# A change to a kernel

A Trainium2 kernel in Tile. Each change is traced through the code before it is run; then its result is given, and at the end why.

## The inputs

From the reference program:

~~~python
kernel_name = 'mk_gnn_preln_d1_gnn_r8_fca230'
_drawn_inputs = setup_inputs
def setup_inputs(seed: int=0):
    np.random.seed(seed)
    _w = jnp.asarray
    def _rec_inputs():
        import jax
        import jax.numpy as jnp
        _gk = jax.random.key(seed)
        x = -0.000202 + 1 * jax.random.normal(jax.random.fold_in(_gk, 1), (6250, 64), jnp.float32)
        _s = jax.random.randint(jax.random.fold_in(_gk, 2), (100000,), 0, 6250, jnp.int32)
        _d = jax.random.randint(jax.random.fold_in(_gk, 3), (100000,), 0, 6250, jnp.int32)
        _loop = jnp.arange(6250, dtype=jnp.int32)
        src = jnp.concatenate([_s, _d, _loop])
        dst = jnp.concatenate([_d, _s, _loop])
        _o = jnp.argsort(dst, stable=True)
        src = src[_o]
        dst = dst[_o]
        edge_attr_64 = -5.16925e-05 + 1.00005 * jax.random.normal(jax.random.fold_in(_gk, 11), (206250, 64), jnp.float32)
        return (x, src, dst, edge_attr_64)
    x, src, dst, edge_attr_64 = _rec_inputs()
    def _L0_gnn_setup():
        import jax, jax.numpy as jnp
        import numpy as np
        N_NODES = 12500
        N_EDGES = 200000
        D = 64
        key = jax.random.key(seed)
        ks = jax.random.split(key, 7)
        x = jax.random.normal(ks[0], (N_NODES, D), dtype=jnp.float32)
        edge_index = jax.random.randint(ks[1], (2, N_EDGES), 0, N_NODES, dtype=jnp.int64)
        edge_attr = jax.random.normal(ks[2], (N_EDGES, D), dtype=jnp.float32)
        s = 1.0 / np.sqrt(D)
        W1 = jax.random.normal(ks[3], (D, D), dtype=jnp.float32) * s
        b1 = jnp.zeros((D,), dtype=jnp.float32)
        W2 = jax.random.normal(ks[4], (D, D), dtype=jnp.float32) * s
        b2 = jnp.zeros((D,), dtype=jnp.float32)
        return {'x': x, 'edge_index': edge_index, 'edge_attr': edge_attr, 'W1': W1, 'b1': b1, 'W2': W2, 'b2': b2}
    _L0_gnn_all = _L0_gnn_setup()
    _L0_gnn_in = {k: v for k, v in _L0_gnn_all.items() if k in ('W1', 'b1', 'W2', 'b2')}
    del _L0_gnn_all
    return {'x': x, 'src': src, 'dst': dst, 'edge_attr_64': edge_attr_64, 'L0_gnn_W1': _L0_gnn_in['W1'], 'L0_gnn_b1': _L0_gnn_in['b1'], 'L0_gnn_W2': _L0_gnn_in['W2'], 'L0_gnn_b2': _L0_gnn_in['b2']}
def setup_inputs(seed=0):
    import zlib
    import numpy as np
    out = dict(_drawn_inputs(seed))
    spreads = {'L0_gnn_b1': (0.0, 0.8), 'L0_gnn_b2': (0.0, 0.8)}
    factors = {}
    for name, (base, spread) in spreads.items():
        noise = np.random.default_rng([zlib.crc32(name.encode()), seed]).standard_normal(out[name].shape)
        drawn = base * np.exp(spread * noise) if base else spread * noise
        out[name] = jnp.asarray(drawn.astype(out[name].dtype))
    for name, factor in factors.items():
        out[name] = (out[name] * factor).astype(out[name].dtype)
    return out
~~~

## The kernel

This version passes the check below. Parts that the changes do not touch are left out, as marked.

~~~python
from contextlib import ExitStack
import concourse.bass as bass
import concourse.tile as tile
from concourse import mybir
from concourse.bass import ds
from concourse.masks import make_identity
from concourse._compat import with_exitstack
F32 = mybir.dt.float32
I32 = mybir.dt.int32
I16 = mybir.dt.int16
BF16 = mybir.dt.bfloat16
F16 = mybir.dt.float16
AF = mybir.ActivationFunctionType
ALU = mybir.AluOpType
AX = mybir.AxisListType
DVE = mybir.EngineType.DVE
N, E, D = 6250, 206250, 64
P = 128
G = 6
GE = P * G
NG = E // GE
TE = E - NG * GE
TP, TG = 71, 6
assert TP * TG == TE
TJ = 3
TD = TJ * P - (TE - P)
C = NG * G
CT = TJ + 1
CP = C + G
W = 32
WB = 512
R = 4
NB = N // (P * R)
TN = N - NB * P * R
EPS = 1e-5
AB = 4
RV = 2
H = 3
PP, RR = 128, 49
NP = PP * RR
assert (PP - 1) * RR < N <= NP
LASTR = N - (PP - 1) * RR
PARTS, BB = 24, 2
S = 32
J = P // S
assert PARTS * BB == RR - 1 and PP == P and PARTS % J == 0
Q = PARTS * S // P
XH = 25
CUTS = [0, 13, 25, 37, 49]
assert CUTS[-1] == RR and XH in CUTS
RAW = 3
F0 = 5
SETS = 3
RG = 2 * SETS
HEAD = 2 * RG - 1
assert (NG + 1 - F0) % HEAD == 0 and SETS == 3
GROUPS = []
for g in range(F0, NG + 1, HEAD):
    GROUPS += [(g, g + 1), (g + 2,), (g + 3, g + 4), (g + 5, g + 6), (g + 7, g + 8), (g + 9, g + 10)]
KS = len(GROUPS)
KD = KS // 2
WHOLE = [gs[0] for gs in GROUPS if len(gs) == 1]
NCH = KS // SETS
CC = SETS * 2 * H
BIAS, STEP, AMONG = 4096, 512, 1024
QW = Q // 2
PLACED = [0, 2, 6, 22, 38, NCH]
RING, AHEAD, EAS = 11, 9, 4
UP, FINE = 2.0 ** 12, 2.0 ** 11
HALF_LAST = 2.0 ** -24 * (1 + 2.0 ** -9)
NUDGE, ODD = 0.12 * 2.0 ** -12, 0.35 * 2.0 ** -12
CHECKS = [NG // 4, NG // 2, 3 * NG // 4, NG - 12]
READY = [min(NG, -(-E * P * R * (c + 1) // (N * GE)) + 1) for c in range(NB)]
# ... lines 74 to 88 left out
):
    nc = tc.nc
    ctx.enter_context(tc.manual_schedule())
    const = ctx.enter_context(tc.tile_pool(name="const", bufs=1))
    work = ctx.enter_context(tc.tile_pool(name="work", bufs=2))
    rank = ctx.enter_context(tc.tile_pool(name="rank", bufs=2))
    dram = ctx.enter_context(tc.tile_pool(name="dram", bufs=1, space=bass.MemoryType.DRAM))
    psum = ctx.enter_context(tc.tile_pool(name="psum", bufs=2, space=bass.MemoryType.PSUM))
    src_sb = const.tile([P, CP], I32, name="src_sb")
    dst_sb = const.tile([P, CP], I32, name="dst_sb")
    FIRST = (F0 + HEAD) * G
    nc.sync.dma_start(out=src_sb[:, :FIRST], in_=src_main[:, :FIRST])
    ln_stack = ExitStack()
    lnp = ln_stack.enter_context(tc.tile_pool(name="ln", bufs=2))
    assert (PP - 1) * RR + XH <= N
    xs = [lnp.tile([PP, n, D], F32, name=f"x{i}", bufs=1) for i, n in enumerate((XH, RR - XH))]
    def x_rows(r, n):
        i = r // XH
        return xs[i][:, r - i * XH:r - i * XH + n]
    eps_sb = const.tile([P, 1], F32, name="eps_sb")
    nc.vector.memset(eps_sb, EPS)
    def x_load(eng, p0, p1, r0, r1, n0):
        i = r0 // XH
        eng.dma_start(out=xs[i][p0:p1, r0 - i * XH:r1 - i * XH].rearrange("p r d -> p (r d)"),
                      in_=bass.AP(tensor=x.tensor, offset=x.offset + n0 * D,
                                  ap=[[RR * D, p1 - p0], [1, (r1 - r0) * D]]))
# ... lines 115 to 122 left out
    warm = const.tile([P, 1], F32, name="warm")
    nc.scalar.activation(warm, eps_sb, AF.Sqrt)
    def tail_load(t_sb, tail):
        flat = tail.rearrange("p j -> (p j)")
        nc.sync.dma_start(out=t_sb[:, CP - CT:CP - 1], in_=flat[:TJ * P].rearrange("(p j) -> p j", j=TJ))
        nc.sync.dma_start(out=t_sb[:, CP - 1:], in_=flat[TE - P:].rearrange("(p j) -> p j", j=1))
    nc.vector.memset(src_sb[:, C:CP - CT], 0.0)
    nc.vector.memset(dst_sb[:, C:CP - CT], 0.0)
    w1_sb = const.tile([P, D], F32, name="w1_sb")
    w2_sb = const.tile([P, D], F32, name="w2_sb")
    b1_sb = const.tile([P, 1], F32, name="b1_sb")
    b2_sb = const.tile([P, D], F32, name="b2_sb")
    ident = lnp.tile([P, P], F32, name="ident", bufs=1)
    make_identity(nc, ident)
    slots = const.tile([P, W], F32, name="slots")
    nc.gpsimd.iota(slots, pattern=[[1, W]], base=1, channel_multiplier=0,
                   allow_small_or_imprecise_dtypes=True)
    ones = const.tile([P, P], F32, name="ones")
    nc.vector.memset(ones, 1.0)
    from0 = const.tile([P, S, H], F16, name="from0")
    nc.gpsimd.iota(from0, pattern=[[1, S], [0, H]], base=AMONG, channel_multiplier=0, allow_small_or_imprecise_dtypes=True)
    ident_b = const.tile([P, P], BF16, name="ident_b")
    nc.vector.tensor_copy(ident_b, ident)
    from_b = const.tile([P, PARTS, H], F16, name="from_b")
    nc.gpsimd.iota(from_b, pattern=[[1, PARTS], [0, H]], base=BIAS // STEP, channel_multiplier=0,
                   allow_small_or_imprecise_dtypes=True)
    ident_h = const.tile([P, P], F16, name="ident_h")
    nc.vector.tensor_copy(ident_h, ident)
    ones_b = const.tile([P, P], F16, name="ones_b")
    nc.vector.memset(ones_b, 1.0)
    ahead_h = const.tile([P, P], F16, name="ahead_h")
    nc.vector.tensor_scalar_mul(ahead_h, ident, float(AMONG))
    weigh_high = const.tile([P, P], F16, name="weigh_high")
    weigh_sign = const.tile([P, P], F16, name="weigh_sign")
    weigh_last = const.tile([P, P], F16, name="weigh_last")
    for t, by in ((weigh_high, FINE), (weigh_sign, 2 * FINE), (weigh_last, -FINE * HALF_LAST)):
        nc.vector.tensor_scalar_mul(t, ident, by)
    upper = const.tile([P, P], F16, name="upper")
    nc.gpsimd.affine_select(out=upper, in_=ones_b, compare_op=ALU.is_gt, fill=0.0, base=0,
                            pattern=[[1, P]], channel_multiplier=-1)
    ids = const.tile([P, Q], F32, name="ids")
# ... lines 164 to 166 left out
    quarter = const.tile([P, 1], F32, name="quarter")
    for j in range(J):
        nc.vector.memset(quarter[j * S:(j + 1) * S], float(j))
    nodes_of = const.tile([P, BB + 1], F32, name="nodes_of")
    nc.gpsimd.iota(nodes_of, pattern=[[PP, BB + 1]], base=1, channel_multiplier=1, allow_small_or_imprecise_dtypes=True)
    hp = const.tile([PP, RR, 2, D], F16, name="hp")
    h_rows = dram.tile([NP, D], F32, name="h_rows")
    z = const.tile([P, N + W], F32, name="z")
    zero = const.tile([P, 1], F32, name="zero")
    nc.vector.memset(zero, 0.0)
    nc.vector.memset(z[:D, N:], 0.0)
    eas = [const.tile([P, 2, G, D], F32, name=f"ea{i}") for i in range(EAS)]
    xgs = [const.tile([P, 2, H, D], F32, name=f"xg{i}") for i in range(RING)]
    RAWS = (F0 + 1) // 2
    set_of = {g: (k, i) for k, gs in enumerate(GROUPS) for i, g in enumerate(gs)}
    set_of.update((g, (g // 2 - RAWS, g % 2)) for g in range(F0))
    def ring(ts, g):
        k, i = set_of[g]
        return ts[(k + RAWS) % len(ts)][:, i]
    raws = {}
    def rows_of(g):
        if g >= F0:
            return ring(xgs, g)
        if g not in raws:
            raws[g] = lnp.tile([P, G, D], F32, name="xr", bufs=F0)
        return raws[g]
    def attr_load(ea, g):
        if g < NG:
            nc.sync.dma_start(out=ea.rearrange("p j d -> p (j d)"),
                              in_=edge_attr[g * GE:(g + 1) * GE, :].rearrange("(p j) d -> p (j d)", j=G))
        else:
            nc.sync.dma_start(out=ea[:, G - CT:G - 1].rearrange("p j d -> p (j d)"),
                              in_=edge_attr[C * P:(C + TJ) * P, :].rearrange("(p j) d -> p (j d)", j=TJ))
            nc.sync.dma_start(out=ea[:, G - 1, :], in_=edge_attr[E - P:, :])
    beats, paces = [], []
    beat = mybir.DependencyInfo(mybir.DependencyClass.Sync, mybir.DependencyReason.ANTI)
    def gather(xg, idx, n, rows, behind=()):
        for j in range(n):
            it = nc.gpsimd.indirect_dma_start(
                out=xg[:, j, :], out_offset=None, in_=rows[:, :],
                in_offset=bass.IndirectOffsetOnAxis(ap=idx[:, j:j + 1], axis=0))
            if j >= n - len(behind):
                tc.add_manual_dep(it.ins, behind[j - n + len(behind)].ins.name, beat, reason="pace")
    def first_col(g):
        return 0 if g < NG else G - CT
    def pool_cols(g):
        return G if g < F0 else 0 if g in WHOLE else G - H
    def fetch(g, behind=()):
        lo, hi = first_col(g), pool_cols(g)
        if hi:
            gather(rows_of(g)[:, lo:], src_sb[:, g * G + lo:g * G + hi], hi - lo, x if g < RAW else h_rows, behind[lo:])
    def load(g, behind=()):
        attr_load(ring(eas, g), g)
        fetch(g, behind)
    def attr_set(k):
        gs = GROUPS[k]
        if len(gs) == 2 and gs[1] < NG:
            g = gs[0]
            nc.sync.dma_start(out=eas[(k + RAWS) % EAS].rearrange("p g j d -> p g (j d)"),
                              in_=edge_attr[g * GE:(g + 2) * GE, :].rearrange("(g p j) d -> p g (j d)", g=2, j=G))
        else:
            for g in gs:
                attr_load(ring(eas, g), g)
    pending = [(g, j) for k in range(AHEAD, KS) for g in GROUPS[k] for j in range(first_col(g), pool_cols(g))]
    assert all(5 * (set_of[g][0] - RING + 1) <= n for n, (g, j) in enumerate(pending))
    def fetch_next(behind):
        if pending:
            g, j = pending.pop(0)
            gather(rows_of(g)[:, j:], src_sb[:, g * G + j:], 1, h_rows, [behind])
    for g in range(RAW):
# ... lines 237 to 239 left out
    part = const.tile([P, NCH, CC], F16, name="part")
    node = const.tile([P, NCH, CC], F16, name="node")
    assert PARTS <= S
    assert 3 * CC * max(to - c for c, to in zip(PLACED, PLACED[1:])) <= 2 * WB
    def in_all(t, n):
        return t[:, :n].unsqueeze(1).to_broadcast([P, RG, n, H])
    def over(t, n):
        return t.rearrange("p (g j) -> p g j", j=H).unsqueeze(2).to_broadcast([P, RG, n, H])
    def stretches(t_sb, c0, c1):
        g0 = F0 + c0 // 2 * HEAD
        t = t_sb[:, g0 * G:(g0 + (c1 - c0) // 2 * HEAD) * G].rearrange("p (e g j) -> p e g j", g=HEAD, j=G)
        return ((t[:, :, :2, G - H:], 0, slice(0, 2)),
                (t[:, :, 2:3].rearrange("p e o (g j) -> p e (o g) j", j=H), 0, slice(2, 4)),
                (t[:, :, 3:RG - 1, G - H:], 0, slice(4, RG)),
                (t[:, :, RG - 1:, G - H:], 1, slice(0, RG)))
    def places(c0, c1):
        n = c1 - c0
        held = [work.tile([P, WB], F32, name="ow").bitcast(I16) for _ in range(2)]
        def at(i):
            return held[i // 3][:, i % 3 * n * CC:][:, :n * CC].rearrange("p (c s) -> p c s", s=CC)
        own, off, row, second, third = at(0), at(1), at(3), at(4), at(5).bitcast(F16)
        for src, w, gs in stretches(src_sb, c0, c1):
            nc.vector.tensor_copy(own.rearrange("p c s -> p (c s)")
                                  .rearrange("p (e w g j) -> p e w g j", w=2, g=RG, j=H)[:, :, w, gs], src)
            yield
        nc.vector.tensor_scalar(row, own, 1.0 / RR, 0.5 / RR + 0.5, op0=ALU.mult, op1=ALU.add)
        yield
        nc.vector.scalar_tensor_tensor(off, row, float(-RR), own, op0=ALU.mult, op1=ALU.add)
        yield
        it = nc.vector.tensor_scalar(second, off, 1.0 / PARTS, (RR + 0.5) / PARTS - 0.5, op0=ALU.mult, op1=ALU.add)
        if c0 == 2:
            paces.append(it)
        yield
        nc.vector.scalar_tensor_tensor(node[:, c0:c1], second, float(PP), row, op0=ALU.mult, op1=ALU.add)
        yield
        nc.vector.tensor_scalar(third, second, float(BB), quarter[:, 0:1], op0=ALU.is_equal, op1=ALU.mult)
        yield
        nc.vector.scalar_tensor_tensor(off, second, float(-PARTS), off, op0=ALU.mult, op1=ALU.add)
        yield
        it = nc.vector.scalar_tensor_tensor(part[:, c0:c1], off, float(RR + BIAS // STEP), third, op0=ALU.add, op1=ALU.add)
        if c0 == 2:
            paces.append(it)
    spot_rows = dram.tile([NCH * CC, P], BF16, name="spot_rows")
    made = {}
    ats, marks, holds, ranks, spot_i = {}, {}, {}, {}, {}
    def rank_at(c):
        ats[c] = rank.tile([P, RG, PARTS, H], F16, name="at")
        nc.vector.tensor_tensor(ats[c], over(part[:, c], PARTS), in_all(from_b, PARTS), ALU.is_equal)
    def rank_count(c):
        ps = psum.tile([P, RG, PARTS, H], F32, name="rows", bufs=1)
        at = ats[c]
        nc.tensor.matmul(ps, upper, at, start=True, stop=False)
        nc.tensor.matmul(ps, ahead_h, at, start=False, stop=False)
        for d in range(1, H):
            last = nc.tensor.matmul(ps[:, :, :, d:], ones_b, at[:, :, :, :H - d], start=False, stop=(d == H - 1))
        if c < 3:
            beats.append(last)
        made[c] = ps
    def rank_of(c):
        ranks[c] = rank.tile([P, CC], F16, name="rank_of")
        with nc.allow_low_precision("a rank and AMONG make a whole number below 2048"):
            nc.vector.tensor_reduce(ranks[c].rearrange("p (g j) -> p g j", j=H),
                                    made.pop(c).rearrange("p g m j -> p g j m"), AX.X, ALU.max)
        yield
        spot_i[c] = rank.tile([P, CC], I16, name="spot_i")
        it = nc.vector.scalar_tensor_tensor(spot_i[c], part[:, c], float(STEP), ranks[c], op0=ALU.mult, op1=ALU.add)
        if c == 0:
            paces.append(it)
    mark_rows = [const.tile([P, RG, S, H], F16, name=f"marks{i}") for i in range(2)]
    for t in mark_rows:
        nc.vector.memset(t, 0.0)
    def rank_marks(c):
        marks[c] = mark_rows[c % 2]
        nc.vector.tensor_tensor(marks[c][:, :, :PARTS], ats.pop(c), over(node[:, c], PARTS), ALU.mult)
    def rank_holds(c):
        holds[c] = rank.tile([P, RG, S, H], F16, name="holds", bufs=1)
        it = nc.vector.tensor_tensor(holds[c], over(ranks[c], S), in_all(from0, S), ALU.is_equal)
        if c == 0:
            paces.append(it)
    def rank_fits(c):
        rk = ranks.pop(c).rearrange("p (g j) -> p g j", j=H)
        pieces = ((0, 2, G - H), (2, 4, 0), (4, RG, G - H)) if c % 2 == 0 else ((0, RG, G - H),)
        for u, to, c0 in pieces:
            g = GROUPS[c * SETS + u // 2][0]
            if c0:
                mine = slot[:, g * G:(g + to - u) * G].rearrange("p (g j) -> p g j", j=G)[:, :, c0:]
            else:
                mine = slot[:, g * G:(g + 1) * G].rearrange("p (g j) -> p g j", j=H)
            nc.vector.scalar_tensor_tensor(mine, rk[:, u:to], float(AMONG + S), mine, op0=ALU.is_lt, op1=ALU.mult)
            yield
    def rank_turn(c):
        turned = psum.tile([CC, P], BF16, name="rows", bufs=1)
        nc.tensor.transpose(turned, spot_i.pop(c).bitcast(BF16), ident_b)
        made[c] = turned
    def rank_turned(c):
        turned = made.pop(c)
        sp = rank.tile([CC, P], BF16, name="sp")
        nc.scalar.copy(sp, turned)
        nc.sync.dma_start(out=spot_rows[c * CC:(c + 1) * CC, :], in_=sp)
    lines = {}
    def source(c):
        n = RG // 2
        ps = psum.tile([n * S, 2, n * S], F32, name="rows", bufs=1)
        mk, oh = marks.pop(c), holds.pop(c)
        for u in range(2):
            for t in range(H):
                row = lambda a: a[:, u * n:(u + 1) * n, :, t].rearrange("p g s -> p (g s)")
                last = nc.tensor.matmul(ps[:, u], row(mk), row(oh), start=(t == 0), stop=(t == H - 1))
        if c < 2:
            beats.append(last)
        made[c] = ps
    def sourced(c):
        ps, n = made.pop(c), RG // 2
        col = rank.tile([PARTS, RG * S], I16, name="source")
        for i in range(n):
            nc.scalar.copy(col.rearrange("m (u i s) -> m u i s", u=2, s=S)[:, :, i],
                           ps[i * S:i * S + PARTS, :, i * S:(i + 1) * S])
        e, odd = divmod(c, 2)
        if not odd:
            lines[e] = dram.tile([SETS, PARTS, 4 * S], I16, name="source_row", bufs=3)
        u = odd * RG
        for to in (4, 6) if not odd else (8, 12):
            d, v, n = u // 4, u % 4 * S, (to - u) * S
            nc.sync.dma_start(out=lines[e][d, :, v:v + n], in_=col[:, (u - odd * RG) * S:][:, :n])
            u = to
    half_banks = [psum.tile([P, 512], F32, name=f"half{i}", bufs=1) for i in range(3)]
    pick_banks = [psum.tile([P, 2, 512], F32, name=f"pick{i}", bufs=1) for i in range(2)]
# ... lines 367 to 369 left out
    def next_turn():
        turns_made[0] += 1
        return turns[turns_made[0] % 4]
    def ln_head(r, n):
        xv = x_rows(r, n)
        s = lnp.tile([PP, n], F32, name="ln_s")
        nc.vector.tensor_reduce(s, xv, AX.X, ALU.add)
        nc.vector.tensor_scalar_mul(s, s, 1.0 / D)
        nc.vector.tensor_tensor(xv, xv, s.unsqueeze(2).to_broadcast([PP, n, D]), ALU.subtract)
        sq = lnp.tile([PP, n, D], F32, name="ln_sq")
        nc.scalar.activation(sq, xv, AF.Square)
        return r, n, sq
    def ln_var(r, n, sq):
        v = lnp.tile([PP, n], F32, name="ln_v")
        nc.vector.tensor_reduce(v, sq, AX.X, ALU.add)
        nc.scalar.activation(v, v, AF.Sqrt, bias=eps_sb[:PP], scale=1.0 / D)
        return r, n, v
    def ln_rows(r, n, v):
        h = x_rows(r, n)
        nc.vector.reciprocal(v, v)
        nc.vector.tensor_scalar_mul(v, v, UP)
        nc.vector.scalar_tensor_tensor(h, h, 0.0, v.unsqueeze(2).to_broadcast([PP, n, D]),
                                       op0=ALU.max, op1=ALU.mult)
        nc.sync.dma_start(
            out=h_rows.rearrange("(p r) d -> p r d", r=RR)[:, r:r + n].rearrange("p r d -> p (r d)"),
            in_=h.rearrange("p r d -> p (r d)"),
        )
        return r, n, h
    turned_rows = []
    def ln_turn(r, m, h):
        for i in range(0, m, 4):
            n = min(4, m - i)
            pt = next_turn()[:D].rearrange("d (u p) -> d u p", u=4)
            for u in range(n):
                nc.tensor.transpose(pt[:, u, :], h[:, i + u, :], ident[:PP, :PP])
            turned_rows.append((pt, r + i, n))
    def ln_turned():
        zv = z[:D, :NP].rearrange("d (p r) -> d p r", r=RR)
        for pt, r, n in turned_rows:
            nc.scalar.activation(zv[:, :, r:r + n], pt[:, :n].rearrange("d u p -> d p u"), AF.Copy, scale=1.0 / UP)
        turned_rows.clear()
    def ln_parts(r, m, h):
        hi, lo = hp[:, r:r + m, 0], hp[:, r:r + m, 1]
        rest = lnp.tile([PP, m, D], F32, name="rest")
        sign = lnp.tile([PP, m, D], F16, name="sign")
        nc.scalar.copy(hi, h)
        nc.scalar.mul(rest, h, FINE)
        yield
        nc.vector.scalar_tensor_tensor(rest, hi, -FINE, rest, op0=ALU.mult, op1=ALU.add)
        nc.vector.scalar_tensor_tensor(lo, hi, NUDGE, rest, op0=ALU.mult, op1=ALU.add)
        yield
        nc.vector.tensor_tensor(rest, lo, rest, ALU.subtract)
        nc.vector.scalar_tensor_tensor(sign, hi, ODD, rest, op0=ALU.mult, op1=ALU.is_lt)
        yield
        nc.vector.tensor_scalar(sign, sign, -2.0, 1.0, op0=ALU.mult, op1=ALU.add)
        nc.vector.tensor_tensor(hi, hi, sign, ALU.mult)
    def add_attr(y, xg, ea):
        nc.vector.scalar_tensor_tensor(y, xg, 1.0 / UP, ea, op0=ALU.mult, op1=ALU.add)
    def combine(xg, ea, n):
        add_attr(xg[:, :n], xg[:, :n], ea[:, :n])
        nc.scalar.activation(ea[:, :n], xg[:, :n], AF.Relu)
        return ea
    left = const.tile([P, CP], I16, name="left")
    flag = const.tile([1, 1], I32, name="flag")
    most = const.tile([P, len(CHECKS)], F32, name="most")
    def find_left(i):
        lo = CHECKS[i - 1] * G if i else 0
        hi = CHECKS[i] * G if i + 1 < len(CHECKS) else CP
        lf, sl = left[:, lo:hi], slot[:, lo:hi]
        nc.vector.tensor_scalar(lf, sl, 1.0, None, op0=ALU.is_lt)
        yield
        nc.vector.scalar_tensor_tensor(lf, sl, float(W), lf, op0=ALU.is_gt, op1=ALU.add)
        yield
        nc.vector.scalar_tensor_tensor(lf, dst_sb[:, lo:hi], 1.0, lf, op0=ALU.add, op1=ALU.mult)
        if hi == CP:
            nc.vector.memset(left[:TD, CP - 1:], 0.0)
        yield
        nc.vector.tensor_reduce(most[:, i:i + 1], lf, AX.X, ALU.max)
        yield
        if hi < CP:
            return
        done = const.tile([1, NG + 1], F32, name="done")
        for c in range(-1, NB):
            to = READY[c + 1] + 1 if c + 1 < NB else NG + 1
            fr = READY[c] + 1 if c >= 0 else 0
            if fr < to:
                nc.vector.memset(done[:, fr:to], float(P * R * (c + 1)))
        nc.vector.tensor_tensor(done, base, done, ALU.is_lt)
        yield
        late = const.tile([1, 1], F32, name="late")
        nc.vector.tensor_reduce(late, done, AX.X, ALU.max)
        nc.vector.tensor_reduce(most[:, :1], most, AX.X, ALU.max)
        pf = psum.tile([P, R * D], F32, name="rows", bufs=1)
        nc.tensor.matmul(pf[0:1, 0:1], most[:, :1], ones[:, 0:1], start=True, stop=True)
        nc.vector.tensor_tensor(flag, late, pf[0:1, 0:1], ALU.add)
    starts = {}
    def starts_for(g):
        if 0 <= g <= NG and g not in starts:
            g -= g % RV
            n = min(RV, NG + 1 - g)
            _, vals = nc.values_load_multi_w_load_instructions(
                dst_sb[0:1, g * G:(g + n - 1) * G + 1:G], engines=(DVE,), min_val=0, max_val=N - 1,
                skip_runtime_bounds_check_because="dst holds numbers of nodes")
            for k, v in enumerate(vals):
                starts[g + k] = v
    backs, sources, spots, found, picked, halves = {}, {}, {}, {}, {}, [0]
    def source_load(d):
        sources[d] = rank.tile([P, PARTS * 4 * S], I16, name="sources", bufs=1)
        nc.sync.dma_start(out=sources[d], in_=lines[d // SETS][d % SETS].rearrange("(o m) s -> o (m s)", o=1)
                          .to_broadcast([P, PARTS * 4 * S]))
    def spot_load(d):
        spots[d] = rank.tile([P, 4 * H * P], BF16, name="spots", bufs=1)
        nc.sync.dma_start(out=spots[d], in_=spot_rows[d * 4 * H:(d + 1) * 4 * H, :]
                          .rearrange("(o t) s -> o (t s)", o=1).to_broadcast([P, 4 * H * P]))
    def find(d):
        found[d] = hot.tile([P, PARTS * BB + J, 4, S], F16, name="found")
        nc.vector.tensor_scalar(found[d][:, BB * PARTS:].rearrange("p m u s -> p (m u s)"),
                                sources[d][:, :J * 4 * S], nodes_of[:, BB:], None, op0=ALU.is_equal)
        yield
        for b in range(BB):
            for m in (0, PARTS // 2):
                nc.vector.tensor_scalar(
                    found[d][:, b * PARTS + m:b * PARTS + m + PARTS // 2].rearrange("p m u s -> p (m u s)"),
                    sources[d][:, m * 4 * S:(m + PARTS // 2) * 4 * S], nodes_of[:, b:b + 1], None, op0=ALU.is_equal)
                yield
        sources.pop(d)
    def back(d):
        backs[d] = hot.tile([P, QW, 2, 4 * H, P], F16, name="backs")
        for q in range(QW):
            for w in range(2):
                nc.vector.tensor_scalar(backs[d][:, q, w].rearrange("p t s -> p (t s)"), spots[d].bitcast(I16),
                                        ids[:, w * QW + q:w * QW + q + 1], None, op0=ALU.is_equal)
                yield
        spots.pop(d)
    across, turned = {}, {}
    def next_half():
        halves[0] += 1
        return half_banks[halves[0] % 3]
    def across_of(d, q):
        ps = next_half()
        if q == 0:
            nc.tensor.matmul(ps, hp[:, RR - 1].rearrange("p t d -> p (t d)"),
                             found[d][:, BB * PARTS:].rearrange("p m u s -> p (m u s)"), start=True, stop=False)
        for j in range(J):
            m = q * J + j
            for b in range(BB):
                last = nc.tensor.matmul(ps[:, j * P:(j + 1) * P], hp[:, b * PARTS + m].rearrange("p t d -> p (t d)"),
                                        found[d][:, b * PARTS + m].rearrange("p u s -> p (u s)"),
                                        start=(b == 0 and q > 0), stop=(b == BB - 1 and (q > 0 or j == J - 1)))
        beats.append(last)
        across[d, q] = hot.tile([P, 4, J, S], F16, name="across", bufs=3)
        nc.scalar.copy(across[d, q].rearrange("p u j s -> p j u s"), ps.rearrange("p (j u s) -> p j u s", j=J, u=4))
    def turn_of(d, q):
        ps, ac = next_half(), across.pop((d, q))
        for u in range(4):
            last = nc.tensor.matmul(ps[:, u * P:(u + 1) * P], ac[:, u].rearrange("p j s -> p (j s)"), ident_h,
                                    start=True, stop=True)
        turned[d, q] = ps
        return last
    def turn_out(d, q):
        if q == 0:
            picked[d] = hot.tile([P, Q, 4, 2 * D], F16, name="picked")
        nc.scalar.copy(picked[d][:, q].rearrange("p u d -> p (u d)"), turned.pop((d, q)))
    def pick(k, i, t):
        d, u = k // 2, k % 2 * 2 + i
        ps = pick_banks[k % 2][:, i, :2 * H * D].rearrange("p (w t d) -> p w t d", w=2, t=H)
        for q in range(Q):
            it = nc.tensor.matmul(ps[:, :, t], backs[d][:, q % QW, q // QW, u * H + t, :],
                                  picked[d][:, q, u].rearrange("p (w d) -> p w d", w=2), start=(q == 0), stop=(q == Q - 1))
            if (u * H + t) % 2 == q // QW and q % QW == QW - 1 and (u * H + t) % (2 * H) < 2 * H - 1:
                fetch_next(it)
    def norm_edges(xg):
        s = work.tile([P, G], F32, name="raw_s")
# ... lines 543 to 546 left out
        sq = lnp.tile([P, G, D], F32, name="raw_sq")
        nc.scalar.activation(sq, xg, AF.Square)
        fill()
        v = work.tile([P, G], F32, name="raw_v")
        paces.append(nc.vector.tensor_reduce(v, sq, AX.X, ALU.add))
        nc.scalar.activation(v, v, AF.Sqrt, bias=eps_sb, scale=1.0 / D)
        fill()
        nc.vector.reciprocal(v, v)
        it = nc.vector.scalar_tensor_tensor(xg, xg, 0.0, v.unsqueeze(2).to_broadcast([P, G, D]),
                                       op0=ALU.max, op1=ALU.mult)
        paces.append(it)
    aggs, hots, msgs = {}, {}, {}
    def sum_into_z(g):
        at = starts[g]
        nc.vector.tensor_tensor(z[:, ds(at, W)], z[:, ds(at, W)], aggs.pop(g), ALU.add)
    def one_hot(gs):
        n = len(gs) * G
        g = gs[0]
        oh = work.tile([P, 2 * G, W], F32, name="oh", bufs=2)
        mine = slots if g < F0 else slots_in[set_of[g][0] % 2]
        it = nc.vector.tensor_tensor(
            oh[:, :n], slot[:, g * G:g * G + n].unsqueeze(2).to_broadcast([P, n, W]),
            mine.unsqueeze(1).to_broadcast([P, n, W]), ALU.is_equal)
        if g < F0:
            paces.append(it)
        for i, g in enumerate(gs):
            hots[g] = oh[:, i * G:(i + 1) * G]
    def first_messages(g):
        ea, xg = ring(eas, g), rows_of(g)
        if g < RAW:
            norm_edges(xg)
            nc.vector.tensor_tensor(ea, ea, xg, ALU.add)
        else:
            add_attr(ea, xg, ea)
        nc.scalar.activation(ea, ea, AF.Relu)
        msgs[g] = ea
    fetched = {}
    def picks_of(k):
        return pick_banks[k % 2][:, :, :2 * H * D].rearrange("p i (w s) -> p i w s", w=2)
    def decode_parts(k):
        both = work.tile([P, 2, 2, H * D], F16, name="both", bufs=1)
        minus = work.tile([P, 2, H * D], F16, name="minus", bufs=1)
        nc.scalar.copy(both, picks_of(k))
        nc.scalar.activation(minus, both[:, :, 0], AF.Relu, scale=-1.0)
        fetched[k] = both, minus
    def decode_sum(k):
        both, minus = fetched.pop(k)
        for i in range(2):
            terms = (weigh_high, both[:, i, 0]), (weigh_sign, minus[:, i]), (ident_h, both[:, i, 1]), (weigh_last, minus[:, i])
            for j, (weights, rows) in enumerate(terms):
                nc.tensor.matmul(picks_of(k)[:, i, 0], weights, rows, start=(j == 0), stop=(j == len(terms) - 1))
    def decode(k):
        n = len(GROUPS[k])
        ea, xg = eas[(k + RAWS) % EAS][:, :n], xgs[(k + RAWS) % RING]
        h = picks_of(k)[:, :, 0]
        to = ea[:, :, G - H:].rearrange("p g j d -> p g (j d)") if n == 2 else ea[:, 0].rearrange("p (i j) d -> p i (j d)", i=2)
        nc.vector.scalar_tensor_tensor(to, h, 1.0 / (UP * FINE), to, op0=ALU.mult, op1=ALU.add)
        yield
        if n == 2:
            nc.vector.scalar_tensor_tensor(ea[:, :, :G - H].rearrange("p g j d -> p g (j d)"), xg.rearrange("p g j d -> p g (j d)"),
                                           1.0 / UP, ea[:, :, :G - H].rearrange("p g j d -> p g (j d)"), op0=ALU.mult, op1=ALU.add)
            yield
    def messages(k):
        gs = GROUPS[k]
        msg = eas[(k + RAWS) % EAS][:, :len(gs)]
        nc.scalar.activation(msg, msg, AF.Relu)
        for i, g in enumerate(gs):
            msgs[g] = msg[:, i]
    def window_of(g):
        k, i = set_of[g]
        if k < -1:
            return pick_banks[1][:, i, 3 * P + (k + RAWS) * W:][:, :W]
        return pick_banks[k % 2][:, i, 3 * P:][:, :W]
    def window_sum(g):
        lo, oh, msg, pa = first_col(g), hots.pop(g), msgs.pop(g), window_of(g)
        for j in range(lo, G):
            i = (j - lo) % 2
            last = nc.tensor.matmul(pa[i * D:(i + 1) * D], msg[:, j, :], oh[:, j, :], start=(j < lo + 2), stop=(j >= G - 2))
        aggs[g] = pa
        return last
    xbs = {}
    def old_rows(c):
        n0 = c * P * R
        p, r = (P, R) if c < NB else (TN, 1)
        xb = work.tile([P, R, D], F32, name="xb")
        nc.sync.dma_start(out=xb[:p, :r].rearrange("p r d -> p (r d)"),
                          in_=x[n0:n0 + p * r, :].rearrange("(p r) d -> p (r d)", r=r))
        return xb
    def parts_of(c):
        if c < NB:
            return (slice(0, D), 0, P // 2, R), (slice(D, P), P // 2, P // 2, R)
        return ((slice(0, D), 0, TN, 1),)
    def hidden(c):
        p1 = psum.tile([P, P // 2 * R], F32, name="rows", bufs=1)
        xb = xbs.pop(c) if c in xbs else old_rows(c)
        h1 = work.tile([P, R, P // 2], F32, name="h1").rearrange("f r p -> f (r p)")
        for at, p0, p, r in parts_of(c):
            n0 = c * P * R + p0 * r
            nc.tensor.matmul(p1[at, :p * r], w1_sb, z[:, n0:n0 + p * r], start=True, stop=True)
        rows = slice(0, at.stop)
        nc.scalar.activation(h1[rows, :p * r].rearrange("d (r p) -> d r p", r=r),
                             p1[rows, :p * r].rearrange("d (p r) -> d r p", r=r), AF.Relu, bias=b1_sb[rows])
        return h1, xb
    def result(c, h1, xb, bank=None):
        p2 = psum.tile([P, R * D], F32, name="rows", bufs=1) if bank is None else bank[:, :R * D]
        for at, p0, p, r in parts_of(c):
            for k in range(r):
                nc.tensor.matmul(p2[p0:p0 + p, k * D:(k + 1) * D], h1[at, k * p:(k + 1) * p], w2_sb[at],
                                 start=True, stop=True)
        p = p0 + p
        o = work.tile([P, R, D], F32, name="o")
        nc.scalar.copy(o[:p, :r].rearrange("p r d -> p (r d)"), p2[:p, :r * D])
        return o, xb
    def base_rows(c, xb):
        p, r = (P, R) if c < NB else (TN, 1)
        nc.vector.tensor_tensor(xb[:p, :r], xb[:p, :r], b2_sb[:p].unsqueeze(1).to_broadcast([p, r, D]), ALU.add)
    def store(c, o, xb, queue=nc.sync):
        n0 = c * P * R
        p, r = (P, R) if c < NB else (TN, 1)
        nc.vector.tensor_tensor(o[:p, :r], o[:p, :r], xb[:p, :r], ALU.add)
        queue.dma_start(out=out[n0:n0 + p * r, :].rearrange("(p r) d -> p (r d)", r=r),
                        in_=o[:p, :r].rearrange("p r d -> p (r d)"))
    hid, res = {}, {}
    def blocks_behind(gs):
        for c in sorted(hid):
            res[c] = result(c, *hid.pop(c))
        for c in range(NB):
            if READY[c] in gs:
                hid[c] = hidden(c)
    def blocks_out():
        for c in sorted(res):
            if c not in ready:
                ready.add(c)
            else:
                base_rows(c, res[c][1])
                store(c, *res.pop(c))
    ready = set()
    def groups_of(k):
        if k >= 0:
            return GROUPS[k]
        return [g for g in range(F0) if set_of[g][0] == k]
    def chunk(i, then):
        if i % (2 * SETS) == 0 and 0 <= i // (2 * SETS) < NCH:
            then(i // (2 * SETS))
    def is_set(k):
        return 0 <= k < KS
    searches = []
    def sums(k):
        for g in groups_of(k):
            last = window_sum(g)
        beats.append(last)
    def adds(k):
        for g in groups_of(k):
            sum_into_z(g)
            yield
    def weave(*steps):
        steps = [step for step in steps if step is not None]
        while steps:
            steps = [step for step in steps if next(step, True) is None]
    def counting(k, *steps):
        for step in steps:
            c, r = divmod(k + COUNTED[step], SETS)
            if r == 0 and 0 <= c < NCH:
                weave(step(c))
    def counted_by_columns(k):
        for step in (rank_of, rank_at, rank_marks, rank_holds, rank_fits):
            c, r = divmod(k + COUNTED[step], SETS)
            if r == 0 and 0 <= c < NCH:
                yield from step(c) or (None,)
    COUNTED = {rank_at: 13, rank_count: 11, rank_of: 10, rank_turn: 9,
               rank_turned: 9, rank_marks: 9, rank_holds: 9, rank_fits: 9, source: 8, sourced: 8}
    def searching(u):
        for c, to in zip(PLACED[2:], PLACED[3:]):
            if u == max(0, 2 * RG * (c // 2) - 60):
                searches.append(places(c, to))
        if searches and next(searches[0], True):
            searches.pop(0)
    def across_at(a):
        if a < KD * Q:
            across_of(*divmod(a, Q))
    def turn_at(a):
        if a < KD * Q:
            turn_of(*divmod(a, Q))
            turn_out(*divmod(a, Q))
    def other_steps(k):
        if k:
            one_hot(GROUPS[k - 1])
            yield
        if k > 1:
            yield from adds(k - 3)
        for g in groups_of(k - 2):
            starts_for(g)
        searching(2 * k)
        yield
        blocks_out()
        yield
        searching(2 * k + 1)
    def compares(k):
        d, odd = divmod(k, 2)
        if not odd and d + 2 < KD:
            yield from find(d + 2)
        if odd and d + 1 < KD:
            yield from back(d + 1)
    behind = []
    def both_units(k):
        d, odd = divmod(k, 2)
        if k:
            decode_parts(k - 1)
        turn_at(3 * k + 6)
        across_at(3 * k + 8)
        if k:
            decode_sum(k - 1)
        if k > 1:
            messages(k - 2)
        decoded, compared, others = decode(k - 1) if k else iter(()), compares(k), other_steps(k)
        for _ in range(3):
            next(compared, None)
        for _ in range(3):
            next(others, None)
            next(compared, None)
            next(decoded, None)
        if not odd and d + 3 < KD:
            source_load(d + 3)
        if odd and d + 2 < KD:
            spot_load(d + 2)
        weave(decoded, compared, counted_by_columns(k), others)
        behind.extend(groups_of(k - 4))
        for s in range(3):
            if s:
                turn_at(3 * k + 6 + s)
                across_at(3 * k + 8 + s)
            if s == 0:
                counting(k, source, rank_turn)
            if s == 1:
                counting(k, sourced, rank_turned)
                if k % SETS == 2:
                    blocks_behind(behind)
                    behind.clear()
            if s == 2:
                counting(k, rank_count)
                if k % SETS == 0:
                    blocks_behind(behind)
                    behind.clear()
                if k:
                    sums(k - 2)
                if is_set(k + EAS - 2):
                    attr_set(k + EAS - 2)
            for t in range(2):
                pick(k, *divmod(2 * s + t, H))
        for g in GROUPS[k]:
            if g in CHECKS:
                searches.append(find_left(CHECKS.index(g)))
    def fill():
        while split:
            if next(split[0], True) is None:
                return
            split.pop(0)
    slot = const.tile([P, CP], I16, name="slot")
    base = const.tile([1, NG + 1], F32, name="base")
    def bases():
        nc.vector.tensor_copy(dst_sb[0:1, C:C + 1], dst_sb[0:1, CP - CT:CP - CT + 1])
        nc.vector.tensor_copy(base, dst_sb[0:1, 0:C + 1:G])
        pb = psum.tile([P, P * R], F32, name="rows", bufs=1)
        nc.tensor.matmul(pb[:, :NG + 1], ones[0:1, :], base, start=True, stop=True)
        return pb
    def slots_of_edges(pb):
        it = nc.vector.scalar_tensor_tensor(
            slot[:, :C].rearrange("p (g j) -> p g j", j=G),
            dst_sb[:, :C].rearrange("p (g j) -> p g j", j=G), 1.0,
            pb[:, :NG].unsqueeze(2).to_broadcast([P, NG, G]), op0=ALU.add, op1=ALU.subtract)
        paces.append(it)
        nc.vector.scalar_tensor_tensor(
            slot[:, CP - CT:], dst_sb[:, CP - CT:], 1.0,
            pb[:, NG:NG + 1].to_broadcast([P, CT]), op0=ALU.add, op1=ALU.subtract)
        nc.vector.memset(slot[:TD, CP - 1:], 0.0)
        nc.vector.memset(slot[:, C:CP - CT], 1.0)
    for _ in places(0, 2):
        pass
    rank_at(0)
    quarters = list(zip(CUTS, CUTS[1:]))
    heads = [ln_head(r, to - r) for r, to in quarters[:2]]
    rows = []
    for r, to in quarters[2:]:
        v = ln_var(*heads.pop(0))
        heads.append(ln_head(r, to - r))
        rows.append(ln_rows(*v))
    for v in [ln_var(*heads.pop(0)) for _ in range(2)]:
        rows.append(ln_rows(*v))
    rank_count(0)
    nc.scalar.copy(z[D:], zero[D:].to_broadcast([P - D, N + W]))
    weave(rank_of(0))
    rank_marks(0)
    rank_turn(0)
# ... lines 840 to 843 left out
    pb = bases()
    split = [ln_parts(*r) for r in rows]
    nc.sync.dma_start(out=w1_sb[:D], in_=w1)
    nc.sync.dma_start(out=w1_sb[D:], in_=w1)
# ... lines 848 to 851 left out
    for _ in places(2, PLACED[2]):
        pass
    slots_of_edges(pb)
    weave(rank_fits(0))
    load(RAW, paces[:1])
    source_load(0)
    spot_load(0)
    for g in range(F0):
# ... lines 860 to 867 left out
        if g == 1:
            weave(rank_of(1))
            rank_marks(1)
            rank_turn(1)
            rank_holds(1)
            weave(rank_fits(1))
        if g == 2:
            rank_turned(1)
# ... lines 876 to 880 left out
        ln_turned()
        if g < len(rows):
            ln_turn(*rows[g])
        if g >= 1:
            beats.append(window_sum(g - 1))
# ... lines 886 to 901 left out
    for step in (rank_of, rank_marks, rank_holds, rank_fits, rank_turn, rank_turned, source, sourced):
        weave(step(2))
    rank_at(3)
    rank_count(3)
    weave(rank_of(3))
    rank_at(4)
    ln_stack.close()
    hot = ctx.enter_context(tc.tile_pool(name="hot", bufs=2))
    weave(find(0))
    source_load(1)
    weave(back(0))
    for q in range(Q):
        across_of(0, q)
        if q:
            turn_at(q - 1)
    spot_load(1)
    weave(find(1))
    turn_at(Q - 1)
    across_at(Q)
    across_at(Q + 1)
    source_load(2)
    for to in slots_in:
        nc.vector.tensor_copy(to, slots)
    weave(adds(-3))
    weave(adds(-2))
    for k in range(KS):
        both_units(k)
    assert not searches and not pending
    any_left = nc.values_load(flag[0:1, 0:1], min_val=0, max_val=P * N)
    xbs[NB] = old_rows(NB)
    decode_parts(KS - 1)
    decode_sum(KS - 1)
    decoded, summed = decode(KS - 1), adds(KS - 3)
    messages(KS - 2)
    one_hot(GROUPS[KS - 1])
    weave(decoded, summed)
    messages(KS - 1)
    for k in (KS - 2, KS - 1):
        for g in groups_of(k):
            starts_for(g)
    sums(KS - 2)
    weave(adds(KS - 2))
    sums(KS - 1)
    for g in range(KS - 4, KS - 1):
        behind.extend(groups_of(g))
    blocks_behind(behind)
    for c in sorted(res):
        base_rows(c, res[c][1])
        store(c, *res.pop(c))
    weave(adds(KS - 1))
    ends = dict(hid)
    for c in range(NB):
        if READY[c] in groups_of(KS - 1):
            ends[c] = hidden(c)
    ends[NB] = hidden(NB)
    for c in sorted(ends):
        base_rows(c, ends[c][1])
    for i, c in enumerate(sorted(ends)):
        res[c] = result(c, *ends[c], half_banks[i])
    for c in sorted(res):
        store(c, *res[c], nc.scalar if c == NB else nc.sync)
    def all_windows(msg, lf, n):
        for w in range(0, N, WB):
            wn = min(WB, N - w)
            lw = work.tile([P, G], F32, name="lw")
            nc.vector.tensor_scalar(lw[:, :n], lf, float(w), None, op0=ALU.subtract)
            pw = psum.tile([D, WB], F32, name="rows", bufs=1)
            for j in range(n):
                ow = work.tile([P, WB], F32, name="ow")
                nc.vector.tensor_scalar(ow[:, :wn], wide[:, :wn], lw[:, j:j + 1], None, op0=ALU.is_equal)
                nc.tensor.matmul(pw[:, :wn], msg[:, j, :], ow[:, :wn], start=(j == 0), stop=(j == n - 1))
            nc.vector.tensor_tensor(z[:D, w:w + wn], z[:D, w:w + wn], pw[:, :wn], ALU.add)
    wide = hot.tile([P, PARTS * BB + J, 4, S], F16, name="found").rearrange("p m u s -> p (m u s)").bitcast(F32)[:, :WB]
    with tc.If(any_left > 0):
        nc.gpsimd.iota(wide, pattern=[[1, WB]], base=1, channel_multiplier=0, allow_small_or_imprecise_dtypes=True)
        with tc.For_i(0, NG, 1) as i:
            idx = work.tile([P, G], I32, name="idx")
            lf = work.tile([P, G], F32, name="lf")
# ... lines 980 to 996 left out
_OUTS = [((N, D), 'float32')]
def kernel(x, src, dst, edge_attr_64, L0_gnn_W1, L0_gnn_b1, L0_gnn_W2, L0_gnn_b2):
    import numpy as _np
    import concourse.bacc as _bacc
    import concourse.tile as _tile
    from concourse import mybir as _mybir
    from concourse.bass_utils import run_bass_kernel_spmd as _run
    def groups(a):
        a = _np.asarray(a)
        main = a[:NG * GE].reshape(NG, P, G).transpose(1, 0, 2).reshape(P, NG * G)
        return main, a[NG * GE:].reshape(TP, TG)
# ... lines 1008 to 1015 left out
    for name, a in ins.items():
        a = _np.ascontiguousarray(a)
        arrays[f"in_{name}_dram"] = a
        args.append(nc.dram_tensor(f"in_{name}_dram", a.shape, _mybir.dt.from_np(a.dtype), kind="ExternalInput").ap())
    for i, (shape, dtype) in enumerate(_OUTS):
        dt = _mybir.dt.from_np(_np.dtype(dtype))
        args.append(nc.dram_tensor(f"out_{i}_dram", shape, dt, kind="ExternalOutput").ap())
    with _tile.TileContext(nc) as tc:
        kernel_body(tc, *args)
    r = _run(nc, [arrays], core_ids=[0])
    got = tuple(r.results[0][f"out_{i}_dram"] for i in range(len(_OUTS)))
    return got[0]
~~~

## The check

Each version is built for the chip and then run in the instruction-level simulator with its race detector on. The run must end, and the outputs must be finite and agree with the reference within bounds. A version can fail by a data race, a semaphore race, a deadlock, NaN or inf, wrong values, a read of memory that it has not written, or a refusal by the build. The simulator fills memory that was never written with NaN and refuses most reads of bytes that still belong to an earlier tile. Tile gives a tile its slot at its first write; tiles of one tag take their slots in the order in which the code first writes them, while other ready work may be reordered; a deadlock over slots is found when the kernel is built.

## Change 1, to the kernel above

~~~diff
--- before.py
+++ after.py
@@ -583,18 +583,18 @@
     fetched = {}
     def picks_of(k):
         return pick_banks[k % 2][:, :, :2 * H * D].rearrange("p i (w s) -> p i w s", w=2)
-    def decode_parts(k):
-        both = work.tile([P, 2, 2, H * D], F16, name="both", bufs=1)
-        minus = work.tile([P, 2, H * D], F16, name="minus", bufs=1)
-        nc.scalar.copy(both, picks_of(k))
-        nc.scalar.activation(minus, both[:, :, 0], AF.Relu, scale=-1.0)
-        fetched[k] = both, minus
-    def decode_sum(k):
-        both, minus = fetched.pop(k)
-        for i in range(2):
-            terms = (weigh_high, both[:, i, 0]), (weigh_sign, minus[:, i]), (ident_h, both[:, i, 1]), (weigh_last, minus[:, i])
-            for j, (weights, rows) in enumerate(terms):
-                nc.tensor.matmul(picks_of(k)[:, i, 0], weights, rows, start=(j == 0), stop=(j == len(terms) - 1))
+    def decode_parts(k, i):
+        if i == 0:
+            fetched[k] = (work.tile([P, 2, 2, H * D], F16, name="both", bufs=2),
+                          work.tile([P, 2, H * D], F16, name="minus", bufs=2))
+        both, minus = fetched[k]
+        nc.scalar.copy(both[:, i], picks_of(k)[:, i])
+        nc.scalar.activation(minus[:, i], both[:, i, 0], AF.Relu, scale=-1.0)
+    def decode_sum(k, i):
+        both, minus = fetched[k]
+        terms = (weigh_high, both[:, i, 0]), (weigh_sign, minus[:, i]), (ident_h, both[:, i, 1]), (weigh_last, minus[:, i])
+        for j, (weights, rows) in enumerate(terms):
+            nc.tensor.matmul(picks_of(k)[:, i, 0], weights, rows, start=(j == 0), stop=(j == len(terms) - 1))
     def decode(k):
         n = len(GROUPS[k])
         ea, xg = eas[(k + RAWS) % EAS][:, :n], xgs[(k + RAWS) % RING]
@@ -750,34 +750,30 @@
     behind = []
     def both_units(k):
         d, odd = divmod(k, 2)
-        if k:
-            decode_parts(k - 1)
-        turn_at(3 * k + 6)
-        across_at(3 * k + 8)
-        if k:
-            decode_sum(k - 1)
-        if k > 1:
-            messages(k - 2)
-        decoded, compared, others = decode(k - 1) if k else iter(()), compares(k), other_steps(k)
-        for _ in range(3):
+        compared, others = compares(k), other_steps(k)
+        for _ in range(2):
             next(compared, None)
-        for _ in range(3):
-            next(others, None)
-            next(compared, None)
-            next(decoded, None)
         if not odd and d + 3 < KD:
             source_load(d + 3)
         if odd and d + 2 < KD:
             spot_load(d + 2)
-        weave(decoded, compared, counted_by_columns(k), others)
+        weave(compared, counted_by_columns(k), others)
         behind.extend(groups_of(k - 4))
         for s in range(3):
-            if s:
-                turn_at(3 * k + 6 + s)
-                across_at(3 * k + 8 + s)
+            if s == 0 and k:
+                decode_sum(k - 1, 0)
+            turn_at(3 * k + 6 + s)
+            if s == 0 and k:
+                decode_parts(k - 1, 1)
+            across_at(3 * k + 8 + s)
             if s == 0:
                 counting(k, source, rank_turn)
+                if k > 1:
+                    messages(k - 2)
             if s == 1:
+                if k:
+                    decode_sum(k - 1, 1)
+                    weave(decode(k - 1))
                 counting(k, sourced, rank_turned)
                 if k % SETS == 2:
                     blocks_behind(behind)
@@ -791,6 +787,7 @@
                     sums(k - 2)
                 if is_set(k + EAS - 2):
                     attr_set(k + EAS - 2)
+                decode_parts(k, 0)
             for t in range(2):
                 pick(k, *divmod(2 * s + t, H))
         for g in GROUPS[k]:
@@ -929,8 +926,9 @@
     assert not searches and not pending
     any_left = nc.values_load(flag[0:1, 0:1], min_val=0, max_val=P * N)
     xbs[NB] = old_rows(NB)
-    decode_parts(KS - 1)
-    decode_sum(KS - 1)
+    decode_sum(KS - 1, 0)
+    decode_parts(KS - 1, 1)
+    decode_sum(KS - 1, 1)
     decoded, summed = decode(KS - 1), adds(KS - 3)
     messages(KS - 2)
     one_hot(GROUPS[KS - 1])
~~~

### Trace

1. The hunks, in diff order.
   - `decode_parts(k, i)` / `decode_sum(k, i)`: split by PSUM bank `i` of `pick_banks[k % 2]`. Tags `both` and `minus` in `work` go from `bufs=1` to 2, and `fetched[k]` is no longer popped.
   - `both_units`, head: the decode and `messages(k - 2)` calls leave the head. The three advances of `others` and `decoded` are dropped, `compared` is advanced twice instead of six times, and the weave is now `weave(compared, counted_by_columns(k), others)`.
   - `both_units`, `s` loop: it gains `decode_sum(k-1, 0)`, `decode_parts(k-1, 1)`, `messages(k-2)`, `decode_sum(k-1, 1)`, `weave(decode(k-1))`, and `decode_parts(k, 0)` at `s == 2`.
   - Tail: `decode_sum(KS-1, 0)`, `decode_parts(KS-1, 1)`, `decode_sum(KS-1, 1)`.

2. Are the bank-0 picks finished when `decode_parts(k, 0)` reads them? `pick(k, *divmod(2*s+t, H))` with H=3 gives (0,0),(0,1) at s=0, (0,2),(1,0) at s=1 and (1,1),(1,2) at s=2. The read comes before (1,1), so bank 0 has all three and only bank 1 is still to be written. The tile is `[P, 2, 512]` F32, so each `i` is its own 2 KiB bank, and ScalarE on one with TensorE on the other is no collision under the Trainium skill's PSUM page. Data is in place.

3. Does a `start=True` of the windows or of the new sums break an open group? `sums(k-2)` writes columns 384..415 of `pick_banks[k%2]` between closed pick groups. `decode_sum(k-1, i)` writes columns 0..191 of the other bank pair; the windows that `adds(k-3)` reads there sit at 384, and `start` clears bits, not data (the PSUM page of the Trainium skill). No sum is lost.

4. Slots of `both`/`minus`: set k's pair is first written at s=2 of unit k and last read by `decode_sum(k, 1)` at s=1 of unit k+1, before set k+1's pair. Two slots suffice. Slices `both[:, i]` and `picks_of(k)[:, i]` are both [P,2,192]; `minus[:, i]` is [P,192]. Legal for ScalarE and TensorE.

5. Space. Growth is 1536 + 768 = 2304 bytes per partition. Visible totals, rounded to 32 bytes: const 98592, work 18240 with the growth, rank 13632, hot 26624+36864+3072+12288 = 78848. The sum is 209312 against about 212,800, leaving about 3,500. Tiles in omitted lines are not counted; what is printed fits.

6. Does a gather now overwrite `xgs` before the moved `decode(k-1)` reads it? Set s reuses the slot of set s-11, read in unit s-10 at s=1, after two fetches of that unit. Columns per set run 6,0,6,6,6,6 by set modulo 6, so from set 9 the starting index n is 0, 6, 12, 18, 24 (empty), 24, 30. The slack n - 5(s-10) is 5, 6, 7, 8, then 4 for set 14. The tightest case is the fifth fetch of unit 4, at pick (1,1) in s=2, after `decode(3)` in s=1. The write stays behind the read.

7. `messages(k-2)` still follows `decode(k-2)` of the previous unit and precedes `sums(k-2)` at s=2. `attr_set(k+2)`, which reuses that `eas` slot, still comes after `sums(k-2)`. The ring closes on those lines.

8. What else depended on `others` being advanced three times? It carries `searching(2 * k)`, which drives `places`, the only writer of `part` and `node`; `counted_by_columns` reads them in the same weave. Is any column read in the unit that writes it? `places(0, 2)` and `places(2, 6)` run ahead of the loop. Columns 6..21 come from `places(6, 22)`, appended at u = max(0, 36 - 60) = 0.

9. Count of `places(6, 22)`: four stretch copies with a yield each (1-4), row (5), off (6), second (7), node (8), third (9), off (10), and the eleventh advance writes `part[:, c0:c1]` and ends. Each `searching(u)` advances once, with u = 2k and 2k+1 in unit k. The eleventh advance is u = 10, the first search of unit 5.

10. The readers: `COUNTED[rank_at]` is 13, so unit 5 gives divmod(18, 3) = (6, 0), which is `rank_at(6)` reading `part[:, 6]`. `rank_of` gives divmod(15, 3) = (5, 0), so it goes first. `counted_by_columns(5)` therefore advances as: first, the `rank_of(5)` reduction; second, its `spot_i` write, then generator end and the immediate call of `rank_at(6)`.

11. `other_steps(5)`: advance 1 is `one_hot`, 2 and 3 are the two groups of `adds(2)` (GROUPS[2] is a pair), and 4 is `starts_for` plus `searching(10)`.
   - Before: three advances preceded the weave. Round 1 ran the reduction and then advance 4, which wrote `part[:, 6:22]`; round 2 ran `rank_at(6)`. Write, then read.
   - After: no advance precedes the weave. Round 1 is the reduction and `one_hot`; round 2 is `rank_at(6)` and then the first add; `searching(10)` comes in round 4. Read, then write.

12. Can tracked dependencies restore the order? They follow the traced order, so the later write becomes a write-after-read behind `rank_at(6)`. Both are VectorE instructions, traced in that order. `part` is a `bufs=1` const tile with no memset in the printed lines, and only columns 0..5 were written by then. `nc.vector.tensor_tensor(ats[c], over(part[:, c], PARTS), ...)` reads 18 F16 values per partition that nothing has produced.

13. Later chunks: `places(22, 38)` starts at u=72 and writes `part` at u=82, unit 41, while `rank_at(22)` is in unit 53, so there is room. Only chunk 6 is hit. Were the bytes merely NaN, `is_equal` would give zeros, so chunk 6 would select no rows and its edges would also get wrong features. The tail runs sum 0, parts 1, sum 1, then `decode`, in valid order. Lines left out of `kernel` and `norm_edges` do not bear on this.

14. Weighing: the bank split, slots, ring and space hold as far as printed. The reordered weave makes `rank_at(6)` in unit 5 read `part[:, 6]` two rounds before its first write, on every schedule. Forecast: failure by a read of never-written memory, with NaN on the way or wrong values as the less likely labels.

Verdict before the run: it reads memory that it has not written, or goes out of bounds (chance of passing: 4 in 100).

### Result

The version read memory that it had not written, or went out of bounds.

~~~text
RuntimeError: Attempt to read data for sbuf tensor part_222 (id: 53) accessed memory that's uninitialized
~~~

## Trying a fix

Steps 9 to 12 found this fault: `part_222` in the message is the tile `part`, and its uninitialized bytes are column 6, read by `rank_at(6)` in unit 5. A repair has to bring `searching(10)` back into the first round of the weave.

~~~diff
--- before.py
+++ after.py
@@ -758,4 +758,6 @@
         if odd and d + 2 < KD:
             spot_load(d + 2)
+        for _ in range(3):
+            next(others, None)
         weave(compared, counted_by_columns(k), others)
         behind.extend(groups_of(k - 4))
~~~

In unit 5 the first three advances take `one_hot` and both adds, so round 1 writes `part[:, 6:22]` and round 2 runs `rank_at(6)`. No tile grows, and the split decode stays. Later searches keep their units. The remaining risk is a fault hidden behind unit 5: `source_load` and `spot_load` still precede most reads of their single-slot predecessors, though the build accepted that order and the run got past such loads. Chance of passing: 87 in 100.

The patched version passed the check.

The pass confirms the cause, and the patch cures the fault by putting the write of `part[:, 6:22]` first. It takes back the dropped early advances of `others`, in every unit, although only unit 5 needs them. "A repair has to" is too strong: a write before the weave, or a later `rank_at(6)`, would serve too. The split decode stays. The patched version was not run on a chip.

## Why change 1 failed

The deciding rule is that a slice that a VectorE instruction reads must be written before that read in the traced order. Tile's dependencies follow that order, so a read traced first stays first; the rule comes from the code's order and the checker. Before the change, the three early advances of `others` left the search next in line. A chip would be harmed too (not run): `rank_at(6)` would compare leftover bytes, so chunk 6's counts and marks could be wrong.

The trace in hindsight. The forecast of the failure was right. Steps 10 and 11 decided it, on the count in step 9. Step 13 is false in "writes `part` at u=82, unit 41": `find_left(0)`, queued after unit 34 because group 67 lies in set 34, holds the queue for u=70 to 74. `places(22, 38)` advances from u=75 and writes at u=85, unit 42, still before unit 53. Step 5's const total of 98592 seems to include 256 bytes for `slots_in`, whose definition is left out. Step 13's remark on NaN comparing to zeros is a guess that no run shows. The pass of the patched version, which keeps the split decode and double slots, settles the space and slot doubts at the build, and the ring doubts for the simulator only.

To carry over. When a change removes or moves generator advances ahead of a weave, count for each tile filled in stages the advance that writes each slice and the round of its first reader, including every item queued in front.
